# A change to a kernel

A Trainium2 kernel in Tile for eight cores. Each change is traced through the code before it is run; then its result is given, and at the end why.

## The inputs

From the reference program:

~~~python
kernel_name = 'mk_macaron_d2_jaxref_r8_10a10f'
~~~

The reference program's inputs, by name, type and shape, before any split over the cores:

~~~text
L0_attn_x: bfloat16 [8, 256, 128]
L0_attn_gamma: bfloat16 [128]
L0_attn_beta: bfloat16 [128]
L0_attn_W_in: bfloat16 [128, 256]
L0_attn_conv_w: bfloat16 [3, 1, 128]
L0_attn_conv_b: bfloat16 [128]
L0_attn_W_xp: bfloat16 [128, 64]
L0_attn_W_Bg: bfloat16 [128, 16]
L0_attn_W_Cg: bfloat16 [128, 16]
L0_attn_W_dt: bfloat16 [64, 128]
L0_attn_b_dt: bfloat16 [128]
L0_attn_W_Bp: bfloat16 [16, 128]
L0_attn_W_Cp: bfloat16 [16, 128]
L0_attn_A: bfloat16 [128]
L0_attn_D_skip: bfloat16 [128]
L0_attn_W_out: bfloat16 [128, 128]
L0_ffn_Wr1: bfloat16 [128, 32]
L0_ffn_br1: bfloat16 [32]
L0_ffn_Wr2: bfloat16 [32, 8]
L0_ffn_br2: bfloat16 [8]
L0_ffn_Ws1: bfloat16 [128, 512]
L0_ffn_bs1: bfloat16 [512]
L0_ffn_Ws2: bfloat16 [512, 128]
L0_ffn_bs2: bfloat16 [128]
L0_ffn_We1: bfloat16 [8, 128, 512]
L0_ffn_be1: bfloat16 [8, 512]
L0_ffn_We2: bfloat16 [8, 512, 128]
L0_ffn_be2: bfloat16 [8, 128]
L1_attn_splat_positions: bfloat16 [64, 128]
L1_attn_splat_log_scales: bfloat16 [64]
L1_attn_splat_amplitudes: bfloat16 [64]
L1_attn_Wv: bfloat16 [128, 128]
L1_attn_Wo: bfloat16 [128, 128]
L1_ffn_W_r: bfloat16 [128, 128]
L1_ffn_W_k: bfloat16 [128, 128]
L1_ffn_W_v: bfloat16 [128, 128]
L1_ffn_mu_r: bfloat16 [128]
L1_ffn_mu_k: bfloat16 [128]
~~~

## The kernel

This version passes the check below. Lines that stand in the diff are not repeated here, as marked.

~~~python
import math
import concourse.bass as bass
import concourse.tile as tile
from concourse import mybir
F32 = mybir.dt.float32
BF16 = mybir.dt.bfloat16
F16 = mybir.dt.float16
U32 = mybir.dt.uint32
# ... lines 9 to 14 stand in the diff
    return {"L0_attn_x": (("core_a", "core_b", "hbm"), None, None)}
def kernel(tc, ins, outs):
    nc = tc.nc
    V, S, G, T, SP = nc.vector, nc.scalar, nc.gpsimd, nc.tensor, nc.sync
    with (
        tc.tile_pool(name="sb", bufs=1) as sb,
# ... lines 21 to 27 stand in the diff
        def big():
            return ps.tile([128, 4, 256], F32, name="psA", tag="A", bufs=2)
        def mid(shape=(128, 2, 256), dt=F32):
            return ps.tile(list(shape), dt, name="psB", tag="B", bufs=2)
        def row(n):
            return ins[n].rearrange("(o i) -> o i", o=1)
        xb = st([128, 2, 128], BF16, "xb")
        SP.dma_start(out=xb[:], in_=ins["L0_attn_x"][0].rearrange("(p j) d -> p j d", j=2))
# ... lines 36 to 81 stand in the diff
        spl = st([64, 128], BF16, "spl")
        SP.dma_start(out=spl[:], in_=ins["L1_attn_splat_positions"][:, :])
        vec2 = st([2, 64], BF16, "vec2")
        SP.dma_start(out=vec2[0:1, :], in_=row("L1_attn_splat_log_scales"))
        SP.dma_start(out=vec2[1:2, :], in_=row("L1_attn_splat_amplitudes"))
        wz = st([128, 512], BF16, "wz")
        V.memset(wz[:], 0.0)
        def warm(n):
# ... lines 90 to 118 stand in the diff
        G.dma_start(out=wcat[:, 96:112], in_=ins["L0_attn_W_Cg"][:, :])
        wup = st([112, 128], BF16, "wup")
# ... lines 121 to 139 stand in the diff
                bs = wk.tile([128, 6], F32, name="bs", tag="bs")
# ... lines 141 to 149 stand in the diff
            S.activation(r[:], r[:], ACT.Exp, scale=-0.5)
            return r
        def normalize(x, mv, r, dt, name):
            xn = st([128, 2, 128], dt, name + "xn")
            for j in range(2):
                V.tensor_scalar(xn[:, j, :], x[:, j, :], mv[:, j, 0:1], r[:, j:j + 1], ALU.subtract, ALU.mult)
            return xn
        def transpose2(xn, dt):
            ident = idh if dt == F16 else idf
            p = mid((128, 2, 128), dt)
            for j in range(2):
                T.transpose(p[:, j, :], xn[:, j, :], ident[:])
            return p
        def tview(ap):
# ... lines 164 to 224 stand in the diff
                for j in range(2):
                    V.scalar_tensor_tensor(wg[:, j, 0:8], sel2[:, 1, j, :], q[:, j:j + 1], sel2[:, 0, j, :],
# ... lines 227 to 244 stand in the diff
                        S.activation(h[:, :, j * 128:(j + 1) * 128], pa[:, :, j * 128:(j + 1) * 128], ACT.Silu)
                else:
# ... lines 247 to 264 stand in the diff
                for j in range(2):
                    T.transpose(pw[:, j, :], wg[:, j, :], idf[:])
                V.tensor_copy(wgT[:], pw[:])
# ... lines 268 to 342 stand in the diff
        S.activation(dA[:], dl[:], ACT.Exp, scale=Acol)
# ... lines 344 to 349 stand in the diff
        V.tensor_tensor(cs[:], pd[:, 2, :], sz[:], ALU.mult)
        xd = st([128, 256], F32, "xd")
        V.scalar_tensor_tensor(xd[:], xa[:], Dcol, sz[:], ALU.mult, ALU.mult)
        base = st([128, 2, 128], F32, "Abase")
        for j in range(2):
# ... lines 355 to 418 stand in the diff
            S.preload_act_table_set(SILU)
# ... lines 420 to 431 stand in the diff
                xt, wr = xh, wr_h
            pk = mid((128, 256))
            T.matmul(pk[:], wk_h[:, 0, :], xh[:, 1:257], start=True, stop=False)
            T.matmul(pk[:], wk_h[:, 1, :], xh[:, 0:256], start=False, stop=True)
            pr = mid((128, 2, 128))
            for j in range(2):
                T.matmul(pr[:, j, :], tview(xt[:, 1:257])[:, j, :], wr[:, 0, :], start=True, stop=False)
                T.matmul(pr[:, j, :], tview(xt[:, 0:256])[:, j, :], wr[:, 1, :], start=False, stop=True)
            rk = st([128, 256], F32, nm + "rk")
            S.activation(rk[:], pk[:], ACT.Relu)
            ka = st([128, 256], F16, nm + "ka")
            V.tensor_tensor(ka[:], pk[:], rk[:], ALU.mult)
            pv = mid((128, 2, 128))
            for j in range(2):
                T.matmul(pv[:, j, :], tview(ka[:])[:, j, :], wv_q[:], start=True, stop=True)
            th = st([128, 2, 128], F32, nm + "th")
            S.activation(th[:], pr[:], ACT.Tanh, scale=0.5)
            V.scalar_tensor_tensor(th[:], th[:], 1.0, pv[:], ALU.add, ALU.mult)
            if fine:
                warm(6)
            y = st([128, 2, 128], out_dt, nm + "y")
            V.tensor_tensor(y[:], th[:], x[:], ALU.add)
            return y
        x4 = cmix(x3, "K", True, F32)
        S.preload_act_table_set(LNEXP)
        mv = stats(x4, "Gs")
        r = rstd_of(mv, "Gs")
        xn = normalize(x4, mv, r, F16, "Gs")
        p = transpose2(xn, F16)
        pf = p[:].rearrange("q j t -> q (j t)")
        xh = st([128, 256], F16, "Gxh")
        V.tensor_copy(xh[:], pf)
        xq = st([128, 256], F16, "Gxq")
        S.activation(xq[:], pf, ACT.Square)
        pg = mid((128, 2, 64))
        for j in range(2):
            T.matmul(pg[:, j, :], xh[:, j * 128:(j + 1) * 128], pm2[:], start=True, stop=False)
            T.matmul(pg[:, j, :], xq[:, j * 128:(j + 1) * 128], onesh[:], start=False, stop=False)
            T.matmul(pg[:, j, :], ones[:], pT2[:], start=False, stop=True)
        pgT = mid((64, 256))
        T.matmul(pgT[:], pm2[:], xh[:], start=True, stop=False)
        T.matmul(pgT[:], onesh[:], xq[:], start=False, stop=True)
# ... lines 474 to 481 stand in the diff
            V.scalar_tensor_tensor(ga[:, j, :], pg[:, j, :], 0.0, qb[:], ALU.max, ALU.mult)
        ge = st([128, 2, 64], BF16, "ge")
        S.activation(ge[:], ga[:], ACT.Exp)
        gaT = st([64, 256], F32, "gaT")
        V.tensor_scalar(gaT[:], pgT[:], p2c[:], 0.0, ALU.add, ALU.max)
        geT = st([64, 256], BF16, "geT")
        S.activation(geT[:], gaT[:], ACT.Exp, scale=qc[:])
        pM = mid((64, 129))
        for j in range(2):
            T.matmul(pM[:], ge[:, j, :], v1[:, j, :], start=(j == 0), stop=(j == 1))
        Mb = st([64, 129], BF16, "Mb")
        V.tensor_scalar(Mb[:], pM[:], a2[:], None, ALU.mult)
        pO = mid((128, 2, 129))
        for j in range(2):
            T.matmul(pO[:, j, :], geT[:, j * 128:(j + 1) * 128], Mb[:], start=True, stop=True)
        rd = st([128, 2], F32, "rd")
        V.tensor_scalar(rd[:], pO[:, :, 128], 1e-8, None, ALU.add)
        V.reciprocal(rd[:], rd[:])
        x5 = st([128, 2, 128], F32, "x5")
        for j in range(2):
            V.scalar_tensor_tensor(x5[:, j, :], pO[:, j, 0:128], rd[:, j:j + 1], x4[:, j, :], ALU.mult, ALU.add)
        y = cmix(x5, "L", False, BF16)
        every = st([128, 8, 256], BF16, "every")
        with tc.collective(replica_groups=[list(range(8))], shared_outs=[every[:]], sems=1) as cc:
            (recv,) = cc.sems
            cc.remote_dma_broadcast_einops(every[:], y[:].rearrange("p j d -> p (j d)"), remote_sem=recv,
                                           repeat="R p f -> S p R f")
            cc.wait_inc(recv, 16, acquire=[every[:]])
        SP.dma_start(out=outs[0].rearrange("r (p j) d -> p r (j d)", j=2), in_=every[:])
~~~

## The check

Each version is built for the chip and then run in the instruction-level simulator with its race detector on. The run must end, and the outputs must be finite and agree with the reference within bounds. A version can fail by a data race, a semaphore race, a deadlock, NaN or inf, wrong values, a read of memory that it has not written, or a refusal by the build. The simulator fills memory that was never written with NaN and refuses most reads of bytes that still belong to an earlier tile. Tile gives a tile its slot at its first write; tiles of one tag take their slots in the order in which the code first writes them, while other ready work may be reordered; a deadlock over slots is found when the kernel is built.

## Change 1, to the kernel above

~~~diff
--- before.py
+++ after.py
@@ -9,6 +9,7 @@
 ALU = mybir.AluOpType
 ACT = mybir.ActivationFunctionType
 AX = mybir.AxisListType
+E = mybir.EngineType
 LNEXP = "natural_log_exp_and_others"
 SILU = "silu_and_others"
 def input_shard_spec():
@@ -21,7 +22,7 @@
         tc.tile_pool(name="hp", bufs=5) as hp,
         tc.tile_pool(name="wk", bufs=2) as wk,
         tc.tile_pool(name="ps", bufs=1, space=bass.MemoryType.PSUM) as ps,
-        tc.manual_schedule(engines={mybir.EngineType.Activation, mybir.EngineType.SP}),
+        tc.manual_schedule(engines={E.Activation, E.SP, E.DVE, E.PE, E.Pool}),
     ):
         def st(shape, dt, name):
             return sb.tile(shape, dt, name=name)
@@ -36,46 +37,54 @@
         S.preload_act_table_set(LNEXP)
         w1raw = st([128, 9, 512], BF16, "w1raw")
         w2 = st([128, 9, 512], BF16, "w2")
+        bc = st([128, 9, 512], BF16, "bc")
         wr1 = st([128, 32], BF16, "wr1")
+        wr1bc = st([128, 32], BF16, "wr1bc")
         def load_w1(a, b):
-            SP.dma_start(out=w1raw[:, a:b, :], in_=ins["L0_ffn_We1"][a:b].rearrange("e d i -> d e i"))
+            src = ins["L0_ffn_Ws1"].rearrange("(o d) i -> d o i", o=1) if a == 0 else \
+                ins["L0_ffn_We1"][a - 1:b - 1].rearrange("e d i -> d e i")
+            SP.dma_start(out=w1raw[:, a:b, :], in_=src)
         def load_w2(a, b):
-            SP.dma_start(out=w2[:, a:b, :], in_=ins["L0_ffn_We2"][a:b].rearrange("e (p c) n -> p e (c n)", c=4))
-        NB = 3
-        b1r = st([128, NB, 4], BF16, "b1r")
-        br1 = st([32, 1], BF16, "br1")
-        wr2r = st([33, 8], BF16, "wr2r")
-        bc = st([128, 9, 512], BF16, "bc")
+            src = ins["L0_ffn_Ws2"].rearrange("(p c) n -> p (c n)", c=4) if a == 0 else \
+                ins["L0_ffn_We2"][a - 1:b - 1].rearrange("e (p c) n -> p e (c n)", c=4)
+            SP.dma_start(out=w2[:, 0, :] if a == 0 else w2[:, a:b, :], in_=src)
         def load_bc(a, b):
+            if a == 0:
+                SP.dma_start(out=bc[:, 0, :], in_=ins["L0_ffn_Ws1"][127:128, :].partition_broadcast(128))
+                return
             SP.dma_start(out=bc[:, a:b, :],
-                         in_=ins["L0_ffn_We1"][a:b, 127:128, :].rearrange("e o i -> (o e) i").partition_broadcast(128))
+                         in_=ins["L0_ffn_We1"][a - 1:b - 1, 127:128, :].rearrange("e o i -> (o e) i")
+                         .partition_broadcast(128))
+        NB = 2
         load_w1(0, 1)
         SP.dma_start(out=wr1[:], in_=ins["L0_ffn_Wr1"][:, :])
-        SP.dma_start(out=br1[:], in_=ins["L0_ffn_br1"].rearrange("(i o) -> i o", o=1))
-        SP.dma_start(out=b1r[:], in_=ins["L0_ffn_be1"][0:NB].rearrange("e (p c) -> p e c", c=4))
-        load_w1(1, 3)
-        SP.dma_start(out=wr2r[0:32, :], in_=ins["L0_ffn_Wr2"][:, :])
-        SP.dma_start(out=wr2r[32:33, :], in_=row("L0_ffn_br2"))
-        load_w2(0, 2)
-        load_w1(3, 5)
-        load_bc(3, 5)
-        load_w2(2, 4)
-        load_w1(5, 7)
-        load_bc(5, 7)
-        load_w2(4, 6)
-        load_w1(7, 8)
-        SP.dma_start(out=w1raw[:, 8, :], in_=ins["L0_ffn_Ws1"][:, :])
-        load_bc(7, 8)
-        SP.dma_start(out=bc[:, 8, :], in_=ins["L0_ffn_Ws1"][127:128, :].partition_broadcast(128))
-        load_w2(6, 8)
-        SP.dma_start(out=w2[:, 8, :], in_=ins["L0_ffn_Ws2"].rearrange("(p c) n -> p (c n)", c=4))
+        SP.dma_start(out=wr1bc[:], in_=ins["L0_ffn_Wr1"][127:128, :].partition_broadcast(128))
+        load_w1(1, 2)
+        load_w1(2, 3)
+        load_bc(2, 4)
+        load_w2(0, 1)
+        load_w1(3, 4)
+        load_w2(1, 3)
+        load_w1(4, 6)
+        load_bc(4, 6)
+        load_w2(3, 5)
+        load_w1(6, 8)
+        load_bc(6, 9)
+        load_w1(8, 9)
+        load_w2(5, 7)
+        load_w2(7, 9)
         w_in = st([128, 256], BF16, "w_in")
         SP.dma_start(out=w_in[:], in_=ins["L0_attn_W_in"][:, :])
         cwb = st([128, 3, 128], BF16, "cwb")
         SP.dma_start(out=cwb[:], in_=ins["L0_attn_conv_w"].rearrange("k o d -> (o k) d").partition_broadcast(128))
+        vecs = st([8, 128], BF16, "vecs")
+        for i, n in enumerate(("L0_attn_gamma", "L0_attn_beta", "L0_attn_conv_b", "L0_attn_b_dt", "L0_attn_A",
+                               "L0_attn_D_skip", "L1_ffn_mu_r", "L1_ffn_mu_k")):
+            SP.dma_start(out=vecs[i:i + 1, :], in_=row(n))
         w_out = st([128, 128], BF16, "w_out")
         SP.dma_start(out=w_out[:], in_=ins["L0_attn_W_out"][:, :])
-        load_bc(0, NB)
+        load_bc(0, 1)
+        load_bc(1, 2)
         lw = st([128, 5, 128], BF16, "lw")
         for i, n in enumerate(("L1_ffn_W_r", "L1_ffn_W_k", "L1_ffn_W_v", "L1_attn_Wv", "L1_attn_Wo")):
             SP.dma_start(out=lw[:, i, :], in_=ins[n][:, :])
@@ -90,29 +99,40 @@
             p = mid((128, 512))
             for _ in range(n):
                 T.matmul(p[:], wz[:, 0:128], wz[:], start=True, stop=True)
-        warm(11)
-        idf = st([128, 128], F32, "idf")
-        G.memset(idf[:], 0.0)
-        G.affine_select(out=idf[:], in_=idf[:], compare_op=ALU.not_equal, fill=1.0, base=0,
-                        pattern=[[-1, 128]], channel_multiplier=1)
-        idh = st([128, 128], F16, "idh")
-        V.tensor_copy(idh[:], idf[:])
-        idb = st([128, 128], BF16, "idb")
-        V.tensor_copy(idb[:], idf[:])
+        warm(8)
+        eps1 = st([128, 2], F32, "eps1")
+        V.memset(eps1[:, 0:1], 1e-5)
+        V.memset(eps1[:, 1:2], 1e-10)
         xnT_F = [st([128, 256], F16, f"xnTF{i}") for i in range(2)]
         rh = [st([33, 256], F32, f"rh{i}") for i in range(2)]
-        G.memset(xnT_F[0][:], 1.0)
-        G.memset(rh[0][:], 1.0)
+        for i in range(2):
+            V.memset(xnT_F[i][96:128, :], 1.0)
+            V.memset(rh[i][32:33, :], 1.0)
+        iota = st([128, 2, 8], F32, "iota")
+        for e in range(8):
+            V.memset(iota[:, :, e:e + 1], float(e))
+        wgs = [st([128, 2, 9], F32, f"wg{i}") for i in range(2)]
+        for i in range(2):
+            V.memset(wgs[i][:, :, 8:9], 0.5)
+        def eye(dt, name):
+            t = st([128, 128], dt, name)
+            G.memset(t[:], 0.0)
+            G.affine_select(out=t[:], in_=t[:], compare_op=ALU.not_equal, fill=1.0, base=0,
+                            pattern=[[-1, 128]], channel_multiplier=1)
+            return t
+        idh = eye(F16, "idh")
+        b1c = st([128, NB, 4], F32, "b1c")
+        G.dma_start(out=b1c[:, 0, :], in_=ins["L0_ffn_bs1"].rearrange("(p c) -> p c", c=4))
+        G.dma_start(out=b1c[:, 1:NB, :], in_=ins["L0_ffn_be1"][0:NB - 1].rearrange("e (p c) -> p e c", c=4))
+        wr1d = st([128, 32], F16, "wr1d")
+        G.dma_start(out=wr1d[127:128, :], in_=row("L0_ffn_br1"))
+        wr2 = st([33, 8], F32, "wr2")
+        G.dma_start(out=wr2[0:32, :], in_=ins["L0_ffn_Wr2"][:, :])
+        G.dma_start(out=wr2[32:33, :], in_=row("L0_ffn_br2"))
         w1 = st([128, 9, 512], F16, "w1")
-        G.dma_start(out=w1[127:128, 0:8, :], in_=ins["L0_ffn_be1"].rearrange("(o e) i -> o e i", o=1))
-        G.dma_start(out=w1[127:128, 8, :], in_=row("L0_ffn_bs1"))
-        b2 = st([9, 128], F16, "b2")
-        G.dma_start(out=b2[0:8, :], in_=ins["L0_ffn_be2"][:, :])
-        G.dma_start(out=b2[8:9, :], in_=row("L0_ffn_bs2"))
-        vecs = st([8, 128], BF16, "vecs")
-        for i, n in enumerate(("L0_attn_gamma", "L0_attn_beta", "L0_attn_conv_b", "L0_attn_b_dt", "L0_attn_A",
-                               "L0_attn_D_skip", "L1_ffn_mu_r", "L1_ffn_mu_k")):
-            G.dma_start(out=vecs[i:i + 1, :], in_=row(n))
+        G.dma_start(out=w1[127:128, 1:9, :], in_=ins["L0_ffn_be1"].rearrange("(o e) i -> o e i", o=1))
+        G.dma_start(out=w1[127:128, 0, :], in_=row("L0_ffn_bs1"))
+        idf = eye(F32, "idf")
         wcat = st([128, 112], BF16, "wcat")
         G.dma_start(out=wcat[:, 0:64], in_=ins["L0_attn_W_xp"][:, :])
         G.dma_start(out=wcat[:, 64:80], in_=ins["L0_attn_W_Bg"][:, :])
@@ -121,19 +141,38 @@
         G.dma_start(out=wup[0:64, :], in_=ins["L0_attn_W_dt"][:, :])
         G.dma_start(out=wup[64:80, :], in_=ins["L0_attn_W_Bp"][:, :])
         G.dma_start(out=wup[96:112, :], in_=ins["L0_attn_W_Cp"][:, :])
-        iota = st([128, 2, 8], F32, "iota")
-        for e in range(8):
-            G.memset(iota[:, :, e:e + 1], float(e))
-        G.memset(xnT_F[1][:], 1.0)
-        G.memset(rh[1][:], 1.0)
+        b2 = st([9, 128], F16, "b2")
+        G.dma_start(out=b2[0:8, :], in_=ins["L0_ffn_be2"][:, :])
+        G.dma_start(out=b2[8:9, :], in_=row("L0_ffn_bs2"))
+        idb = st([128, 128], BF16, "idb")
+        G.tensor_copy(idb[:], idf[:])
         ones = st([128, 128], F32, "ones")
         G.memset(ones[:], 1.0)
         onesh = st([128, 64], F16, "onesh")
         G.memset(onesh[:], 1.0)
+        xT = st([128, 258], F32, "AxT")
+        G.memset(xT[:, 0:1], 0.0)
+        G.memset(xT[:, 257:258], 0.0)
+        cm = {}
+        for n in "KL":
+            cm[n] = st([128, 257], F16, n + "xh")
+            G.memset(cm[n][:, 0:1], 0.0)
+        Kxt = st([128, 257], F32, "Kxt")
+        G.memset(Kxt[:, 0:1], 0.0)
+        v1 = st([128, 2, 129], BF16, "v1")
+        G.memset(v1[:, :, 128:129], 1.0)
+        POOL_DERIVE = 8
+        G.tensor_tensor(w1[0:127, POOL_DERIVE, :], w1raw[0:127, POOL_DERIVE, :], bc[0:127, POOL_DERIVE, :],
+                        ALU.subtract)
         b2d = st([9, 128], F16, "b2d")
         G.tensor_copy(b2d[:], b2[:])
-        b1c = st([128, NB, 4], F32, "b1c")
-        wr2 = st([33, 8], F32, "wr2")
+        winf = st([128, 128], F32, "winf")
+        wconv = st([128, 3, 128], F32, "wconv")
+        for k in range(3):
+            G.tensor_tensor(wconv[:, k, :], w_in[:, 0:128], cwb[:, k, :], ALU.mult)
+        G.tensor_copy(winf[:], w_in[:, 128:256])
+        woutf = st([128, 128], F32, "woutf")
+        G.tensor_copy(woutf[:], w_out[:])
         def stats(x, name):
             mv = st([128, 2, 2], F32, name + "mv")
             for j in range(2):
@@ -141,9 +180,6 @@
                 V.bn_stats(bs[:], x[:, j, :])
                 V.bn_aggr(mv[:, j, :], bs[:])
             return mv
-        eps1 = st([128, 2], F32, "eps1")
-        V.memset(eps1[:, 0:1], 1e-5)
-        V.memset(eps1[:, 1:2], 1e-10)
         def rstd_of(mv, name, a=1.0, which=0):
             r = st([128, 2], F32, name + "rs")
             S.activation(r[:], mv[:, :, 1], ACT.Ln, bias=eps1[:, which:which + 1], scale=a)
@@ -164,61 +200,62 @@
             return ap.rearrange("q (p j) -> q j p", j=2)
         def derive_w1(e):
             V.tensor_tensor(w1[0:127, e, :], w1raw[0:127, e, :], bc[0:127, e, :], ALU.subtract)
-        def moe(x, idx, first):
+        def moe(x, idx, first, hooks, fill):
             nm = f"F{idx}"
             mv = stats(x, nm)
             r = rstd_of(mv, nm)
             S.preload_act_table_set(SILU)
+            fill()
             xn = normalize(x, mv, r, F16, nm)
+            if first:
+                V.tensor_tensor(wr1d[0:127, :], wr1[0:127, :], wr1bc[0:127, :], ALU.subtract)
             p = transpose2(xn, F16)
             pf = p[:].rearrange("q j t -> q (j t)")
             xnT = xnT_F[idx]
-            xnP = st([128, 256], F16, nm + "xnP")
-            V.tensor_copy(xnP[:], pf)
+            if first:
+                xnP = st([128, 256], F16, nm + "xnP")
+                V.tensor_copy(xnP[:], pf)
             V.tensor_copy(xnT[0:127, :], pf[0:127])
             pr = mid((32, 256))
-            T.matmul(pr[:], wr1[:], xnP[:], start=True, stop=True)
-            if first:
-                S.copy(b1c[:], b1r[:])
-                S.copy(wr2[:], wr2r[:])
-            V.tensor_scalar(rh[idx][0:32, :], pr[:], br1[:], 0.0, ALU.add, ALU.max)
-            pl = mid((128, 2, 8))
-            for j in range(2):
-                T.matmul(pl[:, j, :], rh[idx][:, j * 128:(j + 1) * 128], wr2[:], start=True, stop=True)
             lg = st([128, 2, 8], F32, nm + "lg")
-            V.tensor_copy(lg[:], pl[:])
             m8 = st([128, 2, 8], F32, nm + "m8")
             i8 = st([128, 2, 8], U32, nm + "i8")
-            for j in range(2):
-                V.max(m8[:, j, :], lg[:, j, :])
             dd = st([128, 2, 8], F32, nm + "dd")
-            V.tensor_tensor(dd[:], m8[:], m8[:, :, 0:1].broadcast_to([128, 2, 8]), ALU.subtract)
             ex = st([128, 2, 8], F32, nm + "ex")
             dn = st([128, 2, 8], F32, nm + "dn")
             sm = st([128, 2], F32, nm + "sm")
             q = st([128, 2], F32, nm + "q")
             sel = st([128, 2, 2, 8], F32, nm + "sel")
             sel2 = st([128, 2, 2, 8], F32, nm + "sel2")
-            wg = st([128, 2, 9], F32, nm + "wg")
-            G.memset(wg[:, :, 8:9], 0.5)
-            def gates_exp():
+            wg = wgs[idx]
+            def router1():
+                T.matmul(pr[:], wr1d[:], xnT[:], start=True, stop=True)
+                V.tensor_scalar(rh[idx][0:32, :], pr[:], 0.0, None, ALU.max)
+            def router2():
+                pl = mid((128, 2, 8))
+                for j in range(2):
+                    T.matmul(pl[:, j, :], rh[idx][:, j * 128:(j + 1) * 128], wr2[:], start=True, stop=True)
+                V.tensor_copy(lg[:], pl[:])
+                for j in range(2):
+                    V.max(m8[:, j, :], lg[:, j, :])
+                V.tensor_tensor(dd[:], m8[:], m8[:, :, 0:1].broadcast_to([128, 2, 8]), ALU.subtract)
+            def tanh1():
                 S.activation(ex[:], dd[:], ACT.Tanh, scale=0.5)
+            def gates():
+                i8f = st([128, 2, 2], F32, nm + "i8f")
+                for j in range(2):
+                    V.max_index(i8[:, j, :], m8[:, j, :], lg[:, j, :])
                 V.tensor_scalar(dn[:], ex[:], -1.0, 1.0, ALU.mult, ALU.add)
+                V.tensor_copy(i8f[:], i8[:, :, 0:2])
                 V.reciprocal(dn[:], dn[:])
+                V.tensor_tensor(sel[:, 0, :, :], iota[:], i8f[:, :, 0:1].broadcast_to([128, 2, 8]), ALU.is_equal)
                 V.scalar_tensor_tensor(ex[:], ex[:], 1.0, dn[:], ALU.add, ALU.mult)
+                V.tensor_tensor(sel[:, 1, :, :], iota[:], i8f[:, :, 1:2].broadcast_to([128, 2, 8]), ALU.is_equal)
                 V.reduce_sum(sm[:], ex[:], axis=AX.X)
+                V.tensor_tensor(sel2[:, 0, :, :], sel[:, 0, :, :], sel[:, 1, :, :], ALU.add)
                 V.reciprocal(sm[:], sm[:])
+                V.tensor_tensor(sel2[:, 1, :, :], sel[:, 0, :, :], sel[:, 1, :, :], ALU.subtract)
                 V.scalar_tensor_tensor(q[:], ex[:, :, 1], 1.0, sm[:], ALU.subtract, ALU.mult)
-            def gates_select():
-                for j in range(2):
-                    V.max_index(i8[:, j, :], m8[:, j, :], lg[:, j, :])
-                i8f = st([128, 2, 2], F32, nm + "i8f")
-                V.tensor_copy(i8f[:], i8[:, :, 0:2])
-                for k in range(2):
-                    V.tensor_tensor(sel[:, k, :, :], iota[:], i8f[:, :, k:k + 1].broadcast_to([128, 2, 8]),
-                                    ALU.is_equal)
-                V.tensor_tensor(sel2[:, 0, :, :], sel[:, 0, :, :], sel[:, 1, :, :], ALU.add)
-                V.tensor_tensor(sel2[:, 1, :, :], sel[:, 0, :, :], sel[:, 1, :, :], ALU.subtract)
                 V.tensor_scalar(sel2[:], sel2[:], 0.25, None, ALU.mult)
             def gates_final():
                 S.activation(q[:], q[:], ACT.Tanh, scale=-0.25)
@@ -227,18 +264,20 @@
                                            ALU.mult, ALU.add)
             acc = st([128, 2, 128], F32, nm + "acc")
             wgT = st([9, 2, 128], F16, nm + "wgT")
-            hh = {}
+            hh, pas = {}, {}
             def layer1(e):
                 cols = first and e < NB
-                if first and not cols:
-                    derive_w1(e)
-                pa = big()
+                pa = pas[e] = big()
                 for c in range(4):
                     lw_ = (w1raw if cols else w1)[:, e, :].rearrange("q (p c) -> q c p", c=4)[:, c, :]
                     T.matmul(pa[:, c, :], lw_, (xnP if cols else xnT)[:], start=True, stop=True)
-                h = hh[e] = hp.tile([128, 4, 256], F16, name="h", tag="h")
-                if cols:
-                    for c in range(4):
+            def silu(e, part=None):
+                pa = pas[e]
+                if e not in hh:
+                    hh[e] = hp.tile([128, 4, 256], F16, name="h", tag="h")
+                h = hh[e]
+                if first and e < NB:
+                    for c in range(4) if part is None else part:
                         S.activation(h[:, c, :], pa[:, c, :], ACT.Silu, bias=b1c[:, e, c:c + 1])
                 elif e == 8:
                     for j in range(2):
@@ -247,18 +286,17 @@
                     S.activation(h[:], pa[:], ACT.Silu)
             def layer2(e):
                 h = hh[e]
-                py = [ps.tile([128, 128], F32, name="psY", tag="Y", bufs=2) for _ in range(2)] if e == 8 else None
-                if py is None:
+                if e == 8:
+                    py = [ps.tile([128, 128], F32, name="psY", tag="Y", bufs=2)[:] for _ in range(2)]
+                else:
                     pt = ps.tile([128, 2, 128], F32, name="psY", tag="Y", bufs=2)
                     py = [pt[:, j, :] for j in range(2)]
-                else:
-                    py = [t[:] for t in py]
                 for j in range(2):
                     for c in range(4):
                         T.matmul(py[j], h[:, c, j * 128:(j + 1) * 128], w2[:, e, c * 128:(c + 1) * 128],
                                  start=(c == 0), stop=(c == 3))
                 for j in range(2):
-                    V.scalar_tensor_tensor(acc[:, j, :], py[j], 0.5 if e == 8 else wg[:, j, e:e + 1],
+                    V.scalar_tensor_tensor(acc[:, j, :], py[j], 0.5 if e == 0 else wg[:, j, e - 1:e],
                                            (x if e == 0 else acc)[:, j, :], ALU.mult, ALU.add)
             def bias2():
                 pw = mid((9, 2, 128))
@@ -268,75 +306,110 @@
                 pb = mid((128, 2, 128))
                 for j in range(2):
                     T.matmul(pb[:, j, :], wgT[:, j, :], b2d[:], start=True, stop=True)
+                return pb
+            def add_bias2(pb):
                 V.tensor_tensor(acc[:], acc[:], pb[:], ALU.add)
-            LAG = 3
-            for e in range(9 + LAG):
-                if e < 9:
-                    layer1(e)
-                if e == 1:
-                    gates_exp()
-                    gates_select()
-                if e == 3:
-                    gates_final()
-                if e >= LAG:
-                    layer2(e - LAG)
-                if e == LAG + 4:
-                    bias2()
+            for step in hooks:
+                if callable(step):
+                    step()
+                    continue
+                k, _, a = step.partition(" ")
+                if k == "L1":
+                    layer1(int(a))
+                elif k == "S":
+                    silu(int(a))
+                elif k == "Sa":
+                    silu(int(a), range(0, 2))
+                elif k == "Sb":
+                    silu(int(a), range(2, 4))
+                elif k == "L2":
+                    layer2(int(a))
+                elif k == "D":
+                    derive_w1(int(a))
+                elif k == "B":
+                    pb = bias2()
+                elif k == "BA":
+                    add_bias2(pb)
+                else:
+                    dict(router1=router1, router2=router2, tanh1=tanh1, gates=gates, gates_final=gates_final)[k]()
             S.preload_act_table_set(LNEXP)
-            warm(8)
             return acc
-        x1 = moe(xb, 0, True)
-        pv = mid((128, 16), BF16)
-        T.transpose(pv[:, 0:8], vecs[0:8, :], idb[0:8, 0:8])
+        wcatT = st([112, 128], BF16, "wcatT")
+        wdbc = st([128, 3, 128], F32, "wdbc")
+        def prep_a1():
+            pc = mid((112, 128), BF16)
+            T.transpose(pc[0:80, :], wcat[:, 0:80], idb[:])
+            T.transpose(pc[96:112, :], wcat[:, 96:112], idb[:])
+            V.tensor_copy(wcatT[0:80, :], pc[0:80, :])
+            V.tensor_copy(wcatT[96:112, :], pc[96:112, :])
+        def prep_a2():
+            for i, (a, b) in enumerate(((0, 64), (64, 80), (96, 112))):
+                pm = mid((128, 128))
+                T.matmul(pm[:], wcatT[a:b, :], wup[a:b, :], start=True, stop=True)
+                V.tensor_copy(wdbc[:, i, :], pm[:])
+        steps1 = ["L1 0", "S 0", "router1", "L1 1", "router2", "Sa 1", "tanh1", "Sb 1", "D 2", "L1 2", "S 2",
+                  "L2 0", "gates", "D 3", "gates_final", "L1 3", "S 3", "D 4", "L2 1",
+                  "L1 4", "S 4", "D 5", "L2 2", prep_a1, "L1 5", "S 5", "D 6", "L2 3", prep_a2, "L1 6", "S 6", "D 7",
+                  "L2 4", "B", "L1 7", "S 7", "L2 5", "BA", "L1 8", "S 8", "L2 6", "L2 7", "L2 8"]
+        x1 = moe(xb, 0, True, steps1, lambda: None)
         vt = st([128, 8], F32, "vt")
-        V.tensor_copy(vt[:], pv[:, 0:8])
         gamma, beta, convb, bdt, Acol, Dcol, mur, muk = [vt[:, i:i + 1] for i in range(8)]
-        winf = st([128, 128], F32, "winf")
-        G.tensor_copy(winf[:], w_in[:, 128:256])
-        wconv = st([128, 3, 128], F32, "wconv")
-        for k in range(3):
-            G.tensor_tensor(wconv[:, k, :], w_in[:, 0:128], cwb[:, k, :], ALU.mult)
-        woutf = st([128, 128], F32, "woutf")
-        G.tensor_copy(woutf[:], w_out[:])
-        pc = mid((112, 128), BF16)
-        T.transpose(pc[0:80, :], wcat[:, 0:80], idb[:])
-        T.transpose(pc[96:112, :], wcat[:, 96:112], idb[:])
-        wcatT = st([112, 128], BF16, "wcatT")
-        V.tensor_copy(wcatT[0:80, :], pc[0:80, :])
-        V.tensor_copy(wcatT[96:112, :], pc[96:112, :])
-        wdbc = st([128, 3, 128], F32, "wdbc")
-        for i, (a, b) in enumerate(((0, 64), (64, 80), (96, 112))):
-            pm = mid((128, 128))
-            T.matmul(pm[:], wcatT[a:b, :], wup[a:b, :], start=True, stop=True)
-            V.tensor_copy(wdbc[:, i, :], pm[:])
-        xT = st([128, 258], F32, "AxT")
-        G.memset(xT[:, 0:1], 0.0)
-        G.memset(xT[:, 257:258], 0.0)
+        lwT = st([128, 4, 128], BF16, "lwT")
+        la = st([64, 2], F32, "la")
+        mu1 = st([128, 2], F32, "mu1")
+        qc = st([64, 1], F32, "qc")
+        a2 = st([64, 1], F32, "a2")
+        p2c = st([64, 1], F32, "p2c")
+        pm2 = st([128, 64], F16, "pm2")
+        pT = st([128, 64], F32, "pT")
+        pT2 = st([128, 64], F32, "pT2")
+        spf = st([64, 128], F32, "spf")
+        wvo = st([128, 128], F16, "wvo")
+        qd = st([64, 64], F32, "qd")
+        qb = st([128, 64], F32, "qb")
+        wr_f = st([128, 2, 128], F32, "wr_f")
+        wr_h = st([128, 2, 128], F16, "wr_h")
+        wk_h = st([128, 2, 128], F16, "wk_h")
+        wv_q = st([128, 128], BF16, "wv_q")
+        warm(4)
         mv = stats(x1, "A")
         r2 = rstd_of(mv, "A2", 1.0 + 1e-5, 1)
         r = rstd_of(mv, "A")
         S.preload_act_table_set(SILU)
+        pv = mid((128, 16), BF16)
+        T.transpose(pv[:, 0:8], vecs[0:8, :], idb[0:8, 0:8])
+        V.tensor_copy(vt[:], pv[:, 0:8])
         xn = normalize(x1, mv, r2, F32, "A")
         p = transpose2(xn, F32)
         V.tensor_scalar(tview(xT[:, 1:257]), p[:], gamma, beta, ALU.mult, ALU.add)
-        px = mid((128, 256))
+        pxz = big()
+        px, pz = pxz[:, 0, :], pxz[:, 2, :]
         for k in range(3):
-            T.matmul(px[:], wconv[:, k, :], xT[:, k:k + 256], start=(k == 0), stop=(k == 2))
-        pz = mid((128, 256))
-        T.matmul(pz[:], winf[:], xT[:, 1:257], start=True, stop=True)
+            T.matmul(px, wconv[:, k, :], xT[:, k:k + 256], start=(k == 0), stop=(k == 2))
+        T.matmul(pz, winf[:], xT[:, 1:257], start=True, stop=True)
+        ptw = mid((128, 4, 128), BF16)
+        for i in range(4):
+            T.transpose(ptw[:, i, :], lw[:, i, :], idb[:])
+        S.copy(lwT[:], ptw[:])
         xa = st([128, 256], F32, "xa")
-        S.activation(xa[:], px[:], ACT.Silu, bias=convb)
+        S.activation(xa[:], px, ACT.Silu, bias=convb)
         sz = st([128, 256], F32, "sz")
-        S.activation(sz[:], pz[:], ACT.Silu)
+        S.activation(sz[:], pz, ACT.Silu)
         S.preload_act_table_set(LNEXP)
         pd = big()
         for i in range(3):
             T.matmul(pd[:, i, :], wdbc[:, i, :], xa[:], start=True, stop=True)
-        warm(10)
+        pv2 = mid((64, 2), BF16)
+        T.transpose(pv2[:], vec2[:], idb[0:2, 0:2])
+        pp = mid((128, 64), BF16)
+        T.transpose(pp[:], spl[:], idb[0:64, 0:64])
+        S.activation(qc[:], pv2[:, 0:1], ACT.Exp, scale=-2.0)
         ab = st([128, 256], F32, "ab")
         V.tensor_scalar(ab[:], pd[:, 0, :], bdt, 40.0, ALU.add, ALU.min)
         S.activation(ab[:], ab[:], ACT.Exp)
         S.activation(ab[:], ab[:], ACT.Ln, bias=1.0)
+        V.tensor_scalar(pm2[:], pp[:], -2.0, None, ALU.mult)
+        V.tensor_copy(pT[:], pp[:])
         dl = st([128, 256], F32, "dl")
         V.scalar_tensor_tensor(dl[:], pd[:, 0, :], bdt, ab[:], ALU.add, ALU.max)
         dA = st([128, 256], F32, "dA")
@@ -344,6 +417,18 @@
         u = st([128, 256], F32, "u")
         V.tensor_tensor(u[:], pd[:, 1, :], xa[:], ALU.mult)
         V.tensor_tensor(u[:], u[:], dl[:], ALU.mult)
+        V.tensor_copy(la[:], pv2[:])
+        V.tensor_scalar(qc[:], qc[:], -0.5, None, ALU.mult)
+        V.tensor_scalar(mu1[:], vt[:, 6:8], -1.0, 1.0, ALU.mult, ALU.add)
+        V.tensor_scalar(qd[:], idf[0:64, 0:64], qc[:], None, ALU.mult)
+        V.tensor_tensor(a2[:], la[:, 1:2], la[:, 1:2], ALU.mult)
+        pq = mid((128, 64))
+        T.matmul(pq[:], ones[0:64, :], qd[:], start=True, stop=True)
+        pmv = mid((128, 128))
+        T.matmul(pmv[:], lwT[:, 3, :], lw[:, 4, :], start=True, stop=True)
+        S.copy(wvo[:], pmv[:])
+        S.copy(qb[:], pq[:])
+        warm(4)
         hs = st([128, 256], F32, "hs")
         V.tensor_tensor_scan(hs[:], dA[:], u[:], 0.0, ALU.mult, ALU.add)
         cs = st([128, 256], F32, "cs")
@@ -355,64 +440,32 @@
             V.tensor_scalar(base[:, j, :], x1[:, j, :], mv[:, j, 0:1], r[:, j:j + 1], ALU.subtract, ALU.mult)
         G.tensor_tensor(base[:], base[:], x1[:], ALU.add)
         V.tensor_tensor(hs[:], hs[:], cs[:], ALU.mult)
+        G.tensor_scalar(wr_f[:, 0, :], lwT[:, 0, :], mur, None, ALU.mult)
+        G.tensor_scalar(wr_f[:, 1, :], lwT[:, 0, :], mu1[:, 0:1], None, ALU.mult)
+        G.tensor_copy(wr_h[:], wr_f[:])
+        G.tensor_scalar(wk_h[:, 0, :], lwT[:, 1, :], muk, None, ALU.mult)
+        G.tensor_scalar(wk_h[:, 1, :], lwT[:, 1, :], mu1[:, 1:2], None, ALU.mult)
+        G.tensor_scalar(wv_q[:], lwT[:, 2, :], 0.25, None, ALU.mult)
+        G.tensor_tensor(pT2[:], pT[:], pT[:], ALU.mult)
+        G.tensor_tensor(spf[:], spl[:], spl[:], ALU.mult)
         po = mid((128, 2, 128))
         for j in range(2):
             T.matmul(po[:, j, :], tview(xd[:])[:, j, :], woutf[:], start=True, stop=False)
             T.matmul(po[:, j, :], tview(hs[:])[:, j, :], woutf[:], start=False, stop=True)
         x2 = st([128, 2, 128], F32, "x2")
         V.tensor_tensor(x2[:], base[:], po[:], ALU.add)
-        warm(8)
-        for e in range(NB):
-            derive_w1(e)
-        x3 = moe(x2, 1, False)
-        mu1 = st([128, 2], F32, "mu1")
-        V.tensor_scalar(mu1[:], vt[:, 6:8], -1.0, 1.0, ALU.mult, ALU.add)
-        pv2 = mid((64, 2), BF16)
-        T.transpose(pv2[:], vec2[:], idb[0:2, 0:2])
-        la = st([64, 2], F32, "la")
-        V.tensor_copy(la[:], pv2[:])
-        lwT = st([128, 4, 128], BF16, "lwT")
-        for i in range(4):
-            pt = mid((128, 128), BF16)
-            T.transpose(pt[:], lw[:, i, :], idb[:])
-            V.tensor_copy(lwT[:, i, :], pt[:])
-        wr_f = st([128, 2, 128], F32, "wr_f")
-        G.tensor_scalar(wr_f[:, 0, :], lwT[:, 0, :], mur, None, ALU.mult)
-        G.tensor_scalar(wr_f[:, 1, :], lwT[:, 0, :], mu1[:, 0:1], None, ALU.mult)
-        wr_h = st([128, 2, 128], F16, "wr_h")
-        G.tensor_copy(wr_h[:], wr_f[:])
-        wk_h = st([128, 2, 128], F16, "wk_h")
-        G.tensor_scalar(wk_h[:, 0, :], lwT[:, 1, :], muk, None, ALU.mult)
-        G.tensor_scalar(wk_h[:, 1, :], lwT[:, 1, :], mu1[:, 1:2], None, ALU.mult)
-        wv_q = st([128, 128], BF16, "wv_q")
-        G.tensor_scalar(wv_q[:], lwT[:, 2, :], 0.25, None, ALU.mult)
-        pm = mid((128, 128))
-        T.matmul(pm[:], lwT[:, 3, :], lw[:, 4, :], start=True, stop=True)
-        wvo = st([128, 128], F16, "wvo")
-        V.tensor_copy(wvo[:], pm[:])
-        pp = mid((128, 64), BF16)
-        T.transpose(pp[:], spl[:], idb[0:64, 0:64])
-        pm2 = st([128, 64], F16, "pm2")
-        V.tensor_scalar(pm2[:], pp[:], -2.0, None, ALU.mult)
-        pT = st([128, 64], F32, "pT")
-        V.tensor_copy(pT[:], pp[:])
-        pT2 = st([128, 64], F32, "pT2")
-        G.tensor_tensor(pT2[:], pT[:], pT[:], ALU.mult)
-        spf = st([64, 128], F32, "spf")
-        p2c = st([64, 1], F32, "p2c")
-        G.tensor_tensor(spf[:], spl[:], spl[:], ALU.mult)
-        V.reduce_sum(p2c[:], spf[:], axis=AX.X)
-        a2 = st([64, 1], F32, "a2")
-        V.tensor_tensor(a2[:], la[:, 1:2], la[:, 1:2], ALU.mult)
-        qc = st([64, 1], F32, "qc")
-        S.activation(qc[:], la[:, 0:1], ACT.Exp, scale=-2.0)
-        V.tensor_scalar(qc[:], qc[:], -0.5, None, ALU.mult)
-        pq = mid((128, 64))
-        qd = st([64, 64], F32, "qd")
-        V.tensor_scalar(qd[:], idf[0:64, 0:64], qc[:], None, ALU.mult)
-        T.matmul(pq[:], ones[0:64, :], qd[:], start=True, stop=True)
-        qb = st([128, 64], F32, "qb")
-        V.tensor_copy(qb[:], pq[:])
+        warm(4)
+        def fill2():
+            for e in range(NB):
+                derive_w1(e)
+        def prep_p2():
+            V.reduce_sum(p2c[:], spf[:], axis=AX.X)
+        steps2 = ["router1", "L1 0", "S 0", "router2", "L1 1", "tanh1", "S 1", "gates", "L1 2", "S 2", "gates_final",
+                  "L2 0", "L1 3", "S 3", "L1 4", "L2 1", "S 4", "L2 2", "L1 5", "B", "S 5",
+                  "L2 3", "BA", "L1 6", "S 6", "L2 4", prep_p2, "L1 7", "S 7", "L2 5", "L1 8", "S 8", "L2 6", "L2 7",
+                  "L2 8"]
+        x3 = moe(x2, 1, False, steps2, fill2)
+        warm(4)
         def cmix(x, nm, fine, out_dt):
             mv = stats(x, nm)
             r = rstd_of(mv, nm)
@@ -420,12 +473,10 @@
             dt = F32 if fine else F16
             xn = normalize(x, mv, r, dt, nm)
             p = transpose2(xn, dt)
-            xh = st([128, 257], F16, nm + "xh")
-            G.memset(xh[:, 0:1], 0.0)
+            xh = cm[nm]
             V.tensor_copy(tview(xh[:, 1:257]), p[:])
             if fine:
-                xt = st([128, 257], F32, nm + "xt")
-                G.memset(xt[:, 0:1], 0.0)
+                xt = Kxt
                 S.copy(tview(xt[:, 1:257]), p[:])
                 wr = wr_f
             else:
@@ -474,8 +525,6 @@
         pvv = ps.tile([128, 2, 128], F32, name="psY", tag="Y", bufs=2)
         for j in range(2):
             T.matmul(pvv[:, j, :], xh[:, j * 128:(j + 1) * 128], wvo[:], start=True, stop=True)
-        v1 = st([128, 2, 129], BF16, "v1")
-        G.memset(v1[:, :, 128:129], 1.0)
         S.copy(v1[:, :, 0:128], pvv[:])
         ga = st([128, 2, 64], F32, "ga")
         for j in range(2):
~~~

### Trace

1. Hunks in order.
- Alias `E`; the manual schedule now also covers DVE, PE and Pool.
- Loads: slot 0 of `w1raw`, `w2`, `bc` becomes the shared expert, slots 1..8 experts 0..7; `NB` 3 to 2; `wr1bc` is new; `b1r`, `br1`, `wr2r` go; `vecs` moves to SP.
- Constants: `wgs`, `eye`, V memsets, casting G loads of `b1c`, `wr1d`, `wr2`; `xT`, `cm`, `Kxt`, `v1`, `wconv`, `woutf` early on G; `POOL_DERIVE`.
- `moe`: split into steps (`router1`, `gates`, `silu`, `layer2`...), run from lists.
- Attention: `prep_a1/2` inside moe 0; `px`/`pz` share one tag A tile; L1 weight preparation moves here.
- `cmix` and the tail use the preset tiles.

2. Do the loads cover every slot under the new numbering? `load_w1`: (0,1),(1,2),(2,3),(3,4),(4,6),(6,8),(8,9) covers 0..8. `load_w2`: (0,1),(1,3),(3,5),(5,7),(7,9). `load_bc`: (2,4),(4,6),(6,9),(0,1),(1,2). The slice `[a - 1:b - 1]` gives expert 0 for slot 1 and expert 7 for slot 8. The shared source has shape [128,1,512] against `w1raw[:, 0:1, :]`. Shapes agree.

3. Is the new numbering used throughout? Biases: `w1[127:128, 1:9, :]` is be1, `w1[127:128, 0, :]` is bs1. `b1c[:, 0, :]` is bs1 and `b1c[:, 1:NB, :]` is be1[0:1], in the same (p c) split as the `lw_` view. Gates: `0.5 if e == 0 else wg[:, j, e - 1:e]`. `b2` keeps 0..7 plus shared at 8, matching column 8 of `wg`, preset to 0.5. `e == 8` is now only a tail split of SiLU and psY. Consistent.

4. Who writes each w1 slot before use? Moe 0 slots 0 and 1 take `w1raw` with `xnP`. Slots 2..7 come from D 2..D 7, each before its L1; slot 8 from the Pool `tensor_tensor` on rows 0:127, all SBUF. `fill2` derives 0 and 1 before layer 1 of moe 1. In moe 1 `xnP` has no value, but `(xnP if cols else xnT)` evaluates it only when `cols` is true.

5. Router with `wr1d`: does the fold preserve the value? Normalized rows sum to zero over 128 features, so subtracting row 127 removes feature 127; `xnT` row 127 is 1 and `wr1d` row 127 is br1. V memset `[96:128]` precedes `V.tensor_copy(xnT[0:127, :], ...)` on V, so row 127 stays 1. Extra F16 rounding of `wr1d` is near 2^-11 relative, the size of the rounding `xn` already has. A top-2 flip for a near tie is possible in principle; nothing printed makes it likely.

6. Operand legality. G loads into F16 and F32 may cast, since the Trainium skill's DMA page gives casts to the GpSimd queue. The SP load of `vecs` needs BF16 sources; the input list gives them as bfloat16. G touches no PSUM: the weight preparation on G reads `lwT`, `pT`, `spl`, all SBUF. `affine_select` on F16 is a new dtype; no limit on it appears in the printed lines.

7. PE in program order: can moe 0 block? Tag A has two slots. `L1 2` needs pa0, released by `S 0`; `L1 3` needs pa1, released by `Sb 1`. ACT runs S 0, Sa 1, tanh1, Sb 1. tanh1 needs `dd`, from `pl`; those matmuls follow `L1 1` on PE, and `L1 2` comes after them, so nothing waits backwards. V runs D 2, L2 0's sums, gates, D 3, gates_final; L2 0 needs only 0.5, so no gate. ACT's gate tanh lies before `S 3`, and V produces `q` after tanh1, which is earlier on ACT. Middle trip: `L1 5`, `S 5`, D 6, `L2 3`; D 6 waits only for loads. Tail: `L2 7` and two psY tiles for 8 follow V's sums in order. At most three or so h tiles live against five.

8. Moe 1 list: `L1 4` precedes `L2 1`, and needs pa2, released by `S 2`. gates needs tanh1, placed after `S 0` on ACT. `S 3` waits for `L1 3`, which follows `L2 0` on PE; `L2 0` needs h0 and a psY slot only. h0..h4 fill five slots; h5 waits for L2 0. Closed, no cycle.

9. Tag B in moe: `pr` is first written in router1, then `pl`. prep_a1 uses one, prep_a2 three in turn, each emptied by V in the same order. Between B and BA only `pb` stays live while no `mid` is called; `pw` is emptied by the copy into `wgT`.

10. Attention tag B order: warm, pv, p, ptw, pv2, pp, pq, pmv, warm, po. ptw takes pv's slot after the `vt` copy; pp waits for `S.copy(lwT[:], ptw[:])`, which precedes the SiLUs. pq takes pp's slot, freed by `pm2` and `pT` on V. V reaches `la` after `ab`, `dl`, `u`, which need `pd`, ahead of pq on PE. pmv takes pv2's slot, whose readers are the ACT Exp and V's `la` copy. warm takes pmv's slot: `S.copy(wvo[:], pmv[:])` waits only for PE work already issued. No wait points forward.

11. PSUM banks. Is one tile for px and pz dangerous? A row of 256 F32 is 1 KiB, so index 0 lies in the first bank and index 2 in the second; pz's start cannot clear px's bits. ACT and V both read `pv2`; the Trainium skill's PSUM page makes even two reads of one bank collide, but the dependency tracker serializes two engines on one bank of a tensor. ptw is 4×128 BF16, 1 KiB, in one bank.

12. Moved reads: `vt` is written before normalize's affine, `convb`, `bdt`, `mur`. `mu1`, `lwT` precede the G products; `spf` precedes `prep_p2`; `idb` is written on G before prep_a1. Zero columns of `xT`, `cm`, `Kxt` and ones of `v1` are set once, by G, and the later writes skip them. `qc` Exp follows the LNEXP preload. All written.

13. `cmix` and splat under fixed order: pv waits for `ka`, freeing pk; warm(6) waits for the Tanh freeing pr; pM waits for `ga`, pO for `gaT`. Each reader precedes on its queue.

14. Weighing: no fault was established. The riskiest new access is the router's read of `wr1d` with `xnT`, closed by the row 127 load and the `[96:128]` memset. Remaining doubt lies in routing near ties and the fully fixed order around the collective. The forecast is a pass.

Verdict before the run: it passes the check (chance of passing: 82 in 100).

### Result

The version passed the check.

## Why change 1 passed

A near version deadlocked:

~~~text
concourse.bass_interp.DeadlockException: Deadlock detected!
Tile psB_568 (needed by I-569, InstMatmult from kernel.py::392) is waiting for a slot of tag 'B' of pool 'ps' (bufs=2); all of that tag's slots are held by psB_562, psB_566.
If the tiles on a line above must be live at the same time, raise bufs= for their tag or give some of them another tag.
Core 0, ins I-570, InstMatmult from kernel.py::392 deadlocked waiting for instruction I-569, InstMatmult from kernel.py::392 to start in instruction I-570
Core 0, ins I-571, InstMatmult from kernel.py::392 deadlocked waiting for instruction I-570, InstMatmult from kernel.py::392 to start in instruction I-571
[cut]
~~~

From that version to this one:

~~~diff
--- before.py
+++ after.py
@@ -344,8 +344,8 @@
             V.tensor_copy(wcatT[96:112, :], pc[96:112, :])
         def prep_a2():
-            pm = mid((128, 3, 128))
             for i, (a, b) in enumerate(((0, 64), (64, 80), (96, 112))):
-                T.matmul(pm[:, i, :], wcatT[a:b, :], wup[a:b, :], start=True, stop=True)
-            V.tensor_copy(wdbc[:], pm[:])
+                pm = mid((128, 128))
+                T.matmul(pm[:], wcatT[a:b, :], wup[a:b, :], start=True, stop=True)
+                V.tensor_copy(wdbc[:, i, :], pm[:])
         steps1 = ["L1 0", "S 0", "router1", "L1 1", "router2", "Sa 1", "tanh1", "Sb 1", "D 2", "L1 2", "S 2",
                   "L2 0", "gates", "D 3", "gates_final", "L1 3", "S 3", "D 4", "L2 1",
@@ -383,9 +383,9 @@
         p = transpose2(xn, F32)
         V.tensor_scalar(tview(xT[:, 1:257]), p[:], gamma, beta, ALU.mult, ALU.add)
-        px = mid((128, 256))
+        pxz = big()
+        px, pz = pxz[:, 0, :], pxz[:, 2, :]
         for k in range(3):
-            T.matmul(px[:], wconv[:, k, :], xT[:, k:k + 256], start=(k == 0), stop=(k == 2))
-        pz = mid((128, 256))
-        T.matmul(pz[:], winf[:], xT[:, 1:257], start=True, stop=True)
+            T.matmul(px, wconv[:, k, :], xT[:, k:k + 256], start=(k == 0), stop=(k == 2))
+        T.matmul(pz, winf[:], xT[:, 1:257], start=True, stop=True)
         ptw = mid((128, 4, 128), BF16)
         for i in range(4):
@@ -393,7 +393,7 @@
         S.copy(lwT[:], ptw[:])
         xa = st([128, 256], F32, "xa")
-        S.activation(xa[:], px[:], ACT.Silu, bias=convb)
+        S.activation(xa[:], px, ACT.Silu, bias=convb)
         sz = st([128, 256], F32, "sz")
-        S.activation(sz[:], pz[:], ACT.Silu)
+        S.activation(sz[:], pz, ACT.Silu)
         S.preload_act_table_set(LNEXP)
         pd = big()
~~~

The easiest place to break is the attention block, where PE, ACT and V now keep program order. On ACT, `S.copy(lwT[:], ptw[:])` stands before both SiLUs that empty `px` and `pz`. The four transposes into `ptw` must therefore get a slot without waiting for those SiLUs.

`pxz = big()` ensures that: `px` and `pz` live in one tag 'A' tile, and tag 'B' runs `pv`, `p`, `ptw`. With two slots, `ptw` takes the slot of `pv`, which is free once `vt` is copied. In tag 'A', `pxz` takes the slot that `S 7` empties and `pd` the one that `S 8` empties.

The near version took both from `mid`. Its message names psB_562 and psB_566 as holders and psB_568 as the tile that waits. The message places I-569 to I-571 at line 392. By the hunk headers that line of the near version lies between `for i in range(4):` (391) and `S.copy(lwT[:], ptw[:])` (393), so it is the transpose into `ptw`. The numbering agrees: three numbers, for the three matmuls into `px`, lie between 562 and 566, and one, for the matmul into `pz`, lies between 566 and 568. They wait for the slot of `px`; its SiLU waits on ACT behind the copy; the copy waits for the transposes. The other lines that differ, in `prep_a2`, do not matter for this deadlock: its tiles are emptied by V before `px` is first written, and they are not among the holders.

The rules come from the message ("bufs=2", all slots held) and from the code's manual order over Activation and PE.

On a chip. No chip run of this version is shown, and a pass in the simulator leaves that open.

The trace in hindsight. Step 10 decided it, with "ptw takes pv's slot after the `vt` copy" and the copy placed before the SiLUs. It did not say that this holds only because `px` and `pz` left tag 'B'. Step 11 treated their shared tile for banks alone and did not count the tag 'A' slots of `pxz` and `pd`. The weighing named `wr1d` as riskiest instead.



The result settles, for this check, the doubts on routing near ties, `affine_select` into F16 and the fixed order around the collective.

To carry over. When PE and ACT are put under manual order and a PSUM tile is added, list each tag's tiles by first write, and check that the reader freeing the slot a new tile takes does not stand, on its own engine, behind a reader of that new tile.
